# A change to a kernel

A Trainium2 kernel in raw Bass for eight cores. Each change is traced through the code before it is run; then its result is given, and at the end why.

## The inputs

The reference program's inputs, by name, type and shape, before any split over the cores:

~~~text
L0_attn_x: float32 [8, 2048, 1024]
L0_attn_W_in: float32 [1024, 3072]
L0_attn_b_in: float32 [3072]
L0_attn_k0: float32 [1, 1024, 128]
L0_attn_k1: float32 [1, 1024, 128]
L0_attn_gamma: float32 [1024]
L0_attn_beta: float32 [1024]
L0_attn_W_out: float32 [1024, 1024]
L0_attn_b_out: float32 [1024]
L0_ffn_enc_W: float32 [1024, 2048]
L0_ffn_enc_b: float32 [2048]
L0_ffn_s2c_W: float32 [2048, 64]
L0_ffn_s2c_b: float32 [64]
L0_ffn_rW1: float32 [64, 64]
L0_ffn_rb1: float32 [64]
L0_ffn_rW2: float32 [64, 8]
L0_ffn_rb2: float32 [8]
L0_ffn_We1: float32 [8, 64, 1024]
L0_ffn_be1: float32 [8, 1024]
L0_ffn_We2: float32 [8, 1024, 64]
L0_ffn_be2: float32 [8, 64]
L0_ffn_c2s_W: float32 [64, 2048]
L0_ffn_c2s_b: float32 [2048]
L0_ffn_dec_W: float32 [2048, 1024]
L0_ffn_dec_b: float32 [1024]
L0_ffn_ln_g: float32 [1024]
L0_ffn_ln_b: float32 [1024]
~~~

## The kernel

This version passes the check below. Parts that the changes do not touch are left out, as marked.

~~~python
import math
import numpy as np
import concourse.bass as bass
import concourse.mybir as mybir
from concourse.bass_utils import run_bass_kernel_spmd
F32 = mybir.dt.float32
BF16 = mybir.dt.bfloat16
Alu = mybir.AluOpType
Act = mybir.ActivationFunctionType
AX = mybir.AxisListType.X
D = 1024
CH = 128
TQ = 512
NTQ = TQ // CH
class Ticks:
    def __init__(self, nc, known):
        self.nc, self.known = nc, known
        self.sems, self.count, self.value = {}, {}, {}
    def sem(self, name):
        if name not in self.sems:
            self.sems[name] = self.nc.alloc_semaphore(name)
        return self.sems[name]
    def _up(self, by, name, key):
        self.count[name] = self.count.get(name, 0) + by
        assert (name, key) not in self.value, (name, key)
        self.value[name, key] = self.count[name]
        return self.sem(name), by
    def up(self, name, *key):
        return self._up(1, name, key)
    def dma(self, name, *key):
        return self._up(16, name, key)
    def at(self, name, *key):
        if self.known is None:
            return self.sem(name), 1
        return self.sem(name), self.known[name, key]
    def all(self, name):
        return self.sem(name), 1 if self.known is None else self.known[name, "all"]
    def table(self):
        out = dict(self.value)
        for name, n in self.count.items():
            out[name, "all"] = n
        return out
def make_consts():
# ... lines 44 to 46 left out
    F = np.stack([np.cos(ang), np.sin(ang)])
    G = np.stack([np.cos(ang).T, np.sin(ang).T]) / 128.0
# ... lines 49 to 55 left out
SHAPES = [
# ... lines 57 to 70 left out
WEIGHTS = [n for n, _ in SHAPES]
BANK_OF = {1: 0, 6: 0, 7: 0, 4: 0, 2: 1, 5: 2, 3: 2}
OPENS = (1, 2, 5)
T_OF = {4: 3, 5: 0, 6: 1, 7: 2}
B_OF = {1: (0, 0), 2: (1, 0), 3: (1, 1)}
READ_BEFORE = {6: "a", 7: "b", 4: "c", 3: "C22"}
LATE = (2, 3, 0, 1)
NR = 7
K1 = 1024
EPS = 1e-5
def in_turn(n):
    out = [(0, 1)]
    for g in range(n):
        out += [(g, 2), (g, 6), (g, 5), (g, 7)]
        if g + 1 < n:
            out.append((g + 1, 1))
        out += [(g, 4), (g, 3)]
    return out
def side_by_side():
    return [(g, p) for p in (1, 2, 6, 5, 7, 4, 3) for g in range(2)]
def plain_slots():
    return [(i, s, j, th) for i in range(3) for s in range(2) for j in range(2) for th in range(2)]
PROJ = ("v", "x1", "x2")
SPIKES, SPIKE_SLOT = [], []
# ... lines 95 to 98 left out
QUADS = {}
# ... lines 100 to 128 left out
def _build(T, known):
    NQ = T // TQ
    nc = bass.Bass("TRN2", target_bir_lowering=False)
    ticks = Ticks(nc, known)
    up, dma, at, every = ticks.up, ticks.dma, ticks.at, ticks.all
    dx = nc.dram_tensor("x", [T, D], F32, kind="ExternalInput").ap()
    dy = nc.dram_tensor("y", [T, D], F32, kind="ExternalOutput").ap()
    dw = {n: nc.dram_tensor(n, s, F32, kind="ExternalInput").ap() for n, s in SHAPES}
    dcF = nc.dram_tensor("cF", [2, 128, 128], F32, kind="ExternalInput").ap()
    dcG = nc.dram_tensor("cG", [2, 128, 128], F32, kind="ExternalInput").ap()
    dcI = nc.dram_tensor("cI", [128, 128], F32, kind="ExternalInput").ap()
    dcJ = nc.dram_tensor("cJ", [128, 128], F32, kind="ExternalInput").ap()
    tw = nc.dram_tensor("tw", [4 * len(QUADS), 128, K1], F32, kind="Internal").ap()
    zcar = nc.dram_tensor("zcar", [4, 128, 2, 512], F32, kind="Internal").ap()
    gdram = nc.dram_tensor("gdram", [2, 8, 512], F32, kind="Internal").ap()
    def sb(name, p, cols):
        return nc.alloc_sbuf_tensor(name, [p, cols], F32).ap()
# ... lines 146 to 174 left out
    pb = [nc.alloc_psum_tensor("pb%d" % i, [128, 512], F32).ap() for i in range(8)]
    F_R, F_I, G_R, G_I, IDENT, JOIN = (s_cons[:, i * 128:(i + 1) * 128] for i in range(6))
    CHUNKS = chunk_order(NQ)
    SLOT = {key: n for n, key in enumerate(CHUNKS)}
    A_OF = {1: 0, 2: 1, 3: 6, 4: 3, 5: 4, 6: 5, 7: 2}
    A5_OF = {1: 0, 2: 1, 3: 1, 4: 3, 5: 4, 6: 0, 7: 2}
    def operand(kind, pr):
        if kind in PROJ:
            return s_m[:, A_OF[pr] * 1024:][:, 0:1024]
        if kind == "enc":
            return s_r2[:, A_OF[pr] * 1024:][:, 0:1024]
        if kind == "out":
            return s_r2[:, A5_OF[pr] * 1024:][:, 0:1024]
        return s_m[:, A5_OF[pr] * 2048:][:, 0:2048]
    def blk(buf, n, size=1024):
        return buf[:, n * size:(n + 1) * size]
    def v_of(h):
        return s_m[:, 7168:9216] if h == 0 else s_u[:, 0:2048]
    def x1_of(h):
        return s_m[:, 9216:11264] if h == 0 else s_u[:, 2048:4096]
    s_small = s_m[:, 10240:11264]
    def utile(t):
        return s_u[:, t * D:(t + 1) * D]
    def xs(n):
        return s_cv[:, n * 1024:(n + 1) * 1024]
    s_lng, s_lnb, s_decb = xs(2), xs(3), xs(4)
    def cvset(u, m):
        return s_cv[:, (u % 3) * 2048 + m * 512:][:, 0:512]
    def part(bank):
        return bank[:, :].rearrange("p (t c) -> p t c", c=256)
    def tmp(bset, n):
        return s_abc[:, bset * 1536 + n * 512:][:, 0:512]
    def dst(kind, g, th, s):
        if kind == "x2":
            return blk(s_r2, 2 * th + g)[:, s * 512:(s + 1) * 512].rearrange("p (t c) -> p t c", c=256)
        if kind in ("v", "x1"):
            buf = (v_of if kind == "v" else x1_of)(g).rearrange("p (t d) -> p t d", d=512)
            return buf[:, 2 * th:2 * th + 2, s * 256:(s + 1) * 256]
        buf = s_u.rearrange("p (t d) -> p t d", d=D)
        return buf[:, 2 * th:2 * th + 2, g * 512 + s * 256:][:, :, 0:256]
    def bias(kind, g, th, s):
        if kind == "x2":
            return s_b2[:, 4 * g + 2 * s:4 * g + 2 * s + 2].unsqueeze(2).broadcast_to([128, 2, 256])
        if kind in ("v", "x1"):
            col = (0 if kind == "v" else 512) + s * 256
            return s_bias[:, col:col + 256].unsqueeze(1).broadcast_to([128, 2, 256])
        if kind == "out":
            return dst(kind, g, th, s)
        return s_decb[:, g * 512 + s * 256:][:, 0:256].unsqueeze(1).broadcast_to([128, 2, 256])
    def weights(kind):
        if kind in PROJ:
            return dw["L0_attn_W_in"][:, PROJ.index(kind) * D:(PROJ.index(kind) + 1) * D], 1024
        if kind == "out":
            return dw["L0_attn_W_out"], 1024
        if kind == "enc":
            return dw["L0_ffn_enc_W"], 1024
        return dw["L0_ffn_dec_W"], 2048
    def quarter(kind, g, i, j, sub):
        w, k = weights(kind)
        r = i * (k // 2) + sub * 512
        c = g * 512 + j * 256
        return w[r:r + 512, c:c + 256].rearrange("(kc p) m -> p kc m", p=128)
    def as_chunk(ap):
        return ap.rearrange("p (kc m) -> p kc m", m=256)
    def stat(name, t):
        o = (("ln12", "ln3", "ln4", "ln5", "ln6").index(name) * 4 + t) * 24
        return lambda lo, hi: s_st[:, o + lo:o + hi]
    def ksp(cj, part_, h):
        return s_ksp[:, cj * 2048 + part_ * 1024 + h * 512:][:, 0:512]
    lg3 = s_gt[:, 0:32].rearrange("p (t e) -> p t e", e=8)
    pr3 = s_gt[:, 32:64].rearrange("p (t e) -> p t e", e=8)
    mk3 = s_gt[:, 64:96].rearrange("p (t e) -> p t e", e=8)
    M1, M2, S12, REC = (s_gt[:, 96 + 4 * i:100 + 4 * i] for i in range(4))
    MHALF, ZERO = s_half[:, 0:2], s_half[:, 2:3]
    def home(n):
        if n >= 6 and n % 2:
            return [blk(s_m, i) for i in range(4)]
        return [blk(s_hb, i) for i in range(3)] + [s_g]
    def staging(m):
        return s_m[:, 4096 + m * 1024:][:, 0:1024] if m < 3 else blk(s_r2, 6)
    def after_slot(n):
        out = []
        for j in range(NTQ):
            for name, at_ in (("st5", 6 * j + 4), ("ap5", 6 * j + 5), ("st6", 6 * j + 7), ("ap6", 6 * j + 8),
                              ("out", 6 * j + 9)):
                if at_ == n:
                    out.append((name, LATE[j]))
            for name, at_ in (("st12", 6 * j + 1), ("ap12", 6 * j + 2), ("turn0", 6 * j + 3), ("turn1", 6 * j + 4)):
                if at_ == n:
                    out.append((name, j))
        return out
    def per_e(a):
        return a.unsqueeze(2).broadcast_to([128, 4, 8])
    def sync_program(sp):
        def load(key):
            n = SLOT[key]
            kind, s, g, pr, sub = key
            if n >= NR:
                old = CHUNKS[n - NR]
                if old[0] in ("we1", "we2"):
                    sp.wait_ge(*at(old[0], old[1], 8 * old[2] + 7))
                elif old[0] == "dec":
                    sp.wait_ge(*at("mm", *old[:4], old[4]))
                elif old[0] in PROJ and old[1] == 0:
                    sp.wait_ge(*at("mm", old[0], 0, old[2], old[3], 1))
                    sp.wait_ge(*at("tw", old[0], old[2]))
                else:
                    sp.wait_ge(*at("mm", *old[:4], 0))
            buf, sem = s_ring[n % NR], dma("ring%d" % (n % NR), *key)
            if kind == "we1":
                sp.dma_start(buf[:, :], dw["L0_ffn_We1"][2 * g:2 * g + 2].rearrange("e k h -> (e k) h")).then_inc(*sem)
            elif kind == "we2":
                sp.dma_start(buf.rearrange("p (e hc m) -> p e hc m", e=2, m=64),
                             dw["L0_ffn_We2"][2 * g:2 * g + 2].rearrange("e (hc p) m -> p e hc m", p=128)
                             ).then_inc(*sem)
            elif kind in PROJ and s == 0:
                sp.dma_start(as_chunk(buf), quarter(kind, g, pr[0], pr[1], 0)).then_inc(*sem)
            elif pr in B_OF:
                sp.dma_start(as_chunk(buf), quarter(kind, g, *B_OF[pr], sub)).then_inc(*sem)
            else:
                if s == (1 if kind in PROJ else 0):
                    sp.wait_ge(*every("tw_out%d" % QUADS[kind, g, sub]))
                sp.dma_start(buf[:, :], tw[4 * QUADS[kind, g, sub] + T_OF[pr]]).then_inc(*sem)
        def rows(q, t):
            return dx[q * TQ + t * 128:q * TQ + (t + 1) * 128, :]
        def carry_in(a, h, cj):
            sp.wait_ge(*at("spill%d%d" % (h, cj), a - 1))
            if cj == 0:
                if h == 0 and a >= 2:
                    sp.wait_ge(*at("ev", "dec", a - 2, 1, "C12"))
                if h == 1:
                    sp.wait_ge(*at("inv", a, 0, 5))
                    sp.wait_ge(*at("w", a, 0, 6))
                to = s_cv[:, 4096:6144].rearrange("p (m c) -> p m c", c=512)[:, 0:3:2, :]
            else:
                to = s_abc[:, 1536:2560].rearrange("p (m c) -> p m c", c=512)
            sp.dma_start(to, zcar[2 * h + cj]).then_inc(*dma("carry%d%d" % (h, cj), a))
        def bias_in(a, h):
            if a or h:
                sp.wait_ge(*(at("ev", "x1", a, 0, "C12" if a else "C22") if h else at("bout", a - 1, 3)))
            for i in range(2):
                col = i * D + h * 512
                sp.dma_start(s_bias[:, i * 512:(i + 1) * 512],
                             dw["L0_attn_b_in"][col:col + 512].unsqueeze(0).broadcast_to([128, 512])
                             ).then_inc(*dma("bias%d" % i, a, h))
        def gates_in(f, pair):
            if pair == 0:
                sp.wait_ge(*at("gdram", f))
            if pair >= 2:
                sp.wait_ge(*at("o_ev", f, pair - 2))
            elif f:
                sp.wait_ge(*at("o_ev", f - 1, pair + 2))
            else:
                sp.wait_ge(*every("tw_out%d" % QUADS["dec", 0, 0]))
                sp.wait_ge(*every("tw_out%d" % QUADS["dec", 1, 0]))
            for e in range(2):
                row = gdram[f % 2, 2 * pair + e:2 * pair + e + 1, :].broadcast_to([64, 512])
                sp.dma_start(s_g[64 * e:64 * e + 64, (pair % 2) * 512:(pair % 2 + 1) * 512], row
                             ).then_inc(*dma("gates%d" % (pair % 2), f, pair, e))
        for t in range(NTQ):
            sp.dma_start(utile(t), rows(0, t)).then_inc(*dma("x%d" % t, 0))
        for p in range(-1, NQ):
# ... lines 337 to 347 left out
            for h in range(2):
# ... lines 349 to 354 left out
                                    load((PROJ[i], 0, h, (j, s), 0))
                    else:
                        for i, (g, pr) in enumerate(in_turn(3)):
                            if i == 12:
                                carry_in(a, h, 0)
                            if i == 14 and h == 0:
                                gates_in(f, 0)
                                gates_in(f, 1)
                            if i == 8 and h == 1:
                                gates_in(f, 2)
                                gates_in(f, 3)
                            load((PROJ[g], a, h, pr, 0))
                if f >= 0:
                    if a == NQ and h == 0:
                        gates_in(f, 0)
                        gates_in(f, 1)
                    for i in range(2):
                        load(("we1", f, 2 * h + i, 0, 0))
                        load(("we2", f, 2 * h + i, 0, 0))
                    if 1 <= a < NQ:
                        sp.wait_ge(*at("ev", "x2", a, h, "C12"))
                        carry_in(a, h, 1)
                if a == NQ and h == 0:
                    gates_in(f, 2)
                    gates_in(f, 3)
            if f >= 0:
                if a < NQ:
                    sp.wait_ge(*at("gate", a, 0, 3))
                    sp.wait_ge(*at("fwd", a, 0, 7))
                sp.wait_ge(*at("s2c", f))
                sp.dma_start(s_small[0:64, :], dw["L0_ffn_c2s_W"][:, 0:1024]
                             ).then_inc(*dma("c2sw", f, 0))
                sp.dma_start(s_small[64:128, :], dw["L0_ffn_c2s_W"][:, 1024:2048]
                             ).then_inc(*dma("c2sw", f, 1))
            if a < NQ:
                for i, (g, pr) in enumerate(side_by_side()):
                    if i == 3:
                        sp.wait_ge(*at("ev", "x1", a, 1, "C12" if a else "C22"))
                        sp.dma_start(s_bias[:, :], dw["L0_attn_b_out"].unsqueeze(0).broadcast_to([128, 1024])
                                     ).then_inc(*dma("bo", a))
# ... lines 395 to 402 left out
            if f >= 0:
                for i, (g, pr) in enumerate(side_by_side()):
# ... lines 405 to 412 left out
                    if i == 9 and a < NQ:
                        sp.wait_ge(*at("tp_xf", a, 1, 7))
                        for n, (to, name) in enumerate(((s_lng, "L0_ffn_ln_g"), (s_lnb, "L0_ffn_ln_b"))):
                            sp.dma_start(to, dw[name].unsqueeze(0).broadcast_to([128, 1024])).then_inc(*dma("lngb", f, n))
                    for sub in range(2):
                        load(("dec", f, g, pr, sub))
                        if a < NQ and i == 9 and sub == 1:
                            sp.wait_ge(*at("c2s", f, 15))
                            sp.dma_start(s_small.rearrange("p (kc m) -> p kc m", m=64),
                                         dw["L0_ffn_s2c_W"].rearrange("(kc p) m -> p kc m", p=128)
# ... lines 423 to 435 left out
    def tensor_program(pe):
# ... lines 437 to 502 left out
        def turn_xf(a, n):
            t = LATE[n]
            for half in range(2):
                if half == 0:
                    pe.wait_ge(*at("app", "ln4", a, t))
                if n:
                    pe.wait_ge(*at("xf_at", a, LATE[n - 1], half))
                for k in range(4):
                    kc = 4 * half + k
                    pe.transpose(pb[6 + half][:, k * 128:(k + 1) * 128], xs(n)[:, kc * 128:(kc + 1) * 128], IDENT
                                 ).then_inc(*up("tp_xf", a, t, kc))
# ... lines 514 to 526 left out
        def join(f):
            pe.wait_ge(*at("part", f))
            pe.matmul(pb[7][:, :], JOIN, s_tmp[:, :], start=True, stop=True).then_inc(*up("join", f))
        def hidden(f):
            pe.wait_ge(*at("cont", f))
            pe.matmul(pb[6][0:64, :], s_rw1[:, :], s_cont[0:64, :], start=True, stop=True).then_inc(*up("rw1", f))
        def logits(f):
            pe.wait_ge(*at("tanh", f))
            for t in range(NTQ):
                mm = pe.matmul(pb[7][:, t * 8:(t + 1) * 8], s_of[0:64, t * 128:(t + 1) * 128], s_rw2[:, :],
                               start=True, stop=True, skip_group_check=True)
            mm.then_inc(*up("rw2", f))
        def turn_gates(f):
            pe.wait_ge(*at("chosen", f))
            for t in range(NTQ):
                mm = pe.transpose(pb[6][0:8, t * 128:(t + 1) * 128], s_gt[:, t * 8:(t + 1) * 8], IDENT)
            mm.then_inc(*up("gates_tp", f))
# ... lines 544 to 573 left out
        def first_layer(f, n):
            pair, hc = n // 8, n % 8
            c = SLOT["we1", f, pair, 0, 0]
            if hc == 0:
                pe.wait_ge(*at("ring%d" % (c % NR), *CHUNKS[c]))
            if n >= 2:
                pe.wait_ge(*at("relu", f, n - 2))
            for e in range(2):
                mm = pe.matmul(pb[2 * (n % 2) + e][:, :], s_ring[c % NR][64 * e:64 * e + 64, hc * 128:(hc + 1) * 128],
                               s_cont[64 * e:64 * e + 64, :], start=True, stop=True, tile_position=(64 * e, 0))
            mm.then_inc(*up("we1", f, n))
        def second_layer(f, n):
            pair, hc = n // 8, n % 8
            c = SLOT["we2", f, pair, 0, 0]
            if hc == 0:
                pe.wait_ge(*at("ring%d" % (c % NR), *CHUNKS[c]))
                if pair:
                    pe.wait_ge(*at("o_ev", f, pair - 1))
            pe.wait_ge(*at("relu", f, n))
            for e in range(2):
                mm = pe.matmul(pb[6][64 * e:64 * e + 64, :], s_ring[c % NR][:, (e * 8 + hc) * 64:(e * 8 + hc + 1) * 64],
                               blk(s_hb, (n % 3) * 2 + e, 512), start=(hc == 0), stop=(hc == 7),
                               tile_position=(0, 64 * e))
            mm.then_inc(*up("we2", f, n))
        def join_of(f):
            pe.wait_ge(*at("of", f, 3))
            pe.matmul(pb[6][:, :], JOIN, s_of[:, :], start=True, stop=True).then_inc(*up("join_of", f))
        def c2s(f, n):
            if n == 0:
                pe.wait_ge(*at("of2", f))
                pe.wait_ge(*at("c2sw", f, 1))
                if f + 1 < NQ:
                    pe.wait_ge(*at("gate", f + 1, 1, 7))
            else:
                pe.wait_ge(*at("c2s", f, 2 * n - 1))
            for e in range(2):
                mm = pe.matmul(pb[6 + e][:, :], s_small[64 * e:64 * e + 64, n * 128:(n + 1) * 128],
                               s_tmp[64 * e:64 * e + 64, :], start=True, stop=True, tile_position=(64 * e, 0))
            mm.then_inc(*up("c2s_mm", f, n))
        pe.wait_ge(*every("setup"))
        for cj in range(2):
            for c in range(8):
                mm = pe.transpose(pb[2 * cj + c // 4][:, (c % 4) * 128:(c % 4 + 1) * 128],
                                  s_cv[:, cj * 1024 + c * 128:cj * 1024 + (c + 1) * 128], IDENT)
                if c % 4 == 3:
                    mm.then_inc(*up("taps_tp", cj, c // 4))
        for cj in range(2):
            for half in range(2):
                pe.wait_ge(*at("taps_ev", cj, half))
# ... lines 623 to 630 left out
        for p in range(-1, NQ):
            f, a = p, p + 1
            if f >= 0:
                ready = 0
                for n, (g, pr) in enumerate(in_turn(4)):
                    waits = ()
                    if pr == 1:
# ... lines 638 to 640 left out
                        if g < 2:
                            waits = (at("ev", *before, "C21"), at("ev", *before, "C11"), at("ev", *before, "C12"))
                        else:
                            waits = (at("sig", f, g - 2, 1, 0), at("ev", *before, "C11"), at("ev", *before, "C12"))
                    elif g == 0:
                        waits = (at("xfS", f, {6: "S2", 5: "S1", 7: "S3", 3: "S4"}.get(pr, "S1")),)
# ... lines 647 to 784 left out
    def vector_program(dv):
        def evict(kind, s, g, step):
            bset = PROJ.index(kind) % 2 if kind in PROJ else g % 2
            sub = 1 if kind == "dec" else 0
            X, Y, Z = (part(pb[3 * bset + i]) for i in range(3))
# ... lines 790 to 797 left out
                dv.tensor_tensor(kept, X, bias(kind, g, th, c), Alu.add).then_inc(*up("ev", kind, s, g, step))
            elif step == "C21":
                dv.tensor_tensor(to, X, bias(kind, g, th, c), Alu.add).then_inc(*up("ev", kind, s, g, step))
            elif step == "C11":
                dv.tensor_tensor(to, kept, Y, Alu.add).then_inc(*up("ev", kind, s, g, step))
            else:
                dv.tensor_tensor(to, kept, Z, Alu.add).then_inc(*up("ev", kind, s, g, step))
        def evict_enc(f, g, step):
            bset = g % 2
            kept = tmp(bset, {"C11": 0, "C12": 1, "C22": 2}[step])
            bank = pb[3 * bset + (1 if step == "C11" else 2)]
            dv.wait_ge(*at("aev", "enc", f, g, {"C11": "a", "C12": "b", "C22": "c"}[step]))
            dv.wait_ge(*at("mm", "enc", f, g, {"C11": 2, "C12": 3, "C22": 7}[step], 0))
            dv.tensor_tensor(kept, kept, bank[:, :], Alu.add).then_inc(*up("ev", "enc", f, g, step))
        def evict_plain(i, h, s, th):
            kind = PROJ[i]
            dv.wait_ge(*at("mm", kind, 0, h, (1, s), th))
            dv.tensor_tensor(dst(kind, h, th, s), part(pb[2 * s + th]), bias(kind, h, th, s), Alu.add
                             ).then_inc(*up("ev", kind, 0, h, ("C11", "C12", "C21", "C22")[2 * th + s]))
        def stats(name, s, t, src):
            st = stat(name, t)
            dv.bn_stats(st(0, 6), src[:, 0:512])
            dv.bn_stats(st(6, 12), src[:, 512:1024])
            dv.drain()
            dv.bn_aggr(st(12, 14), st(0, 12))
            dv.drain()
            if name == "ln12":
                dv.tensor_scalar(st(15, 16), st(13, 14), 1.0 + EPS, EPS * EPS, Alu.mult, Alu.add)
            dv.tensor_scalar(st(14, 15), st(13, 14), EPS, None, Alu.add)
            dv.tensor_scalar(st(20, 21), st(12, 13), -1.0, None, Alu.mult).then_inc(*up("st_" + name, s, t))
# ... lines 828 to 867 left out
        def gate(a, h, u):
            cj, i = u // 4, u % 4
            dv.wait_ge(*at("inv", a, h, u))
            dv.drain()
            if cj == 0:
                x1 = x1_of(h)[:, i * 512:(i + 1) * 512]
                dv.tensor_tensor(x1, pb[7][:, :], x1, Alu.mult).then_inc(*up("gate", a, h, u))
            else:
                x2 = blk(s_r2, 2 * (i // 2) + h).rearrange("p (c q) -> p c q", q=256)
                x2 = x2[:, :, (i % 2) * 128:(i % 2 + 1) * 128]
                dv.tensor_tensor(x2, pb[7].rearrange("p (c t) -> p c t", t=128), x2, Alu.mult
                                 ).then_inc(*up("gate", a, h, u))
        def weigh(f, pair):
            dv.wait_ge(*at("we2", f, 8 * pair + 7))
            dv.wait_ge(*at("gates%d" % (pair % 2), f, pair, 1))
            gates = s_g[:, (pair % 2) * 512:(pair % 2 + 1) * 512]
            to = s_of if pair == 0 else s_tmp
            dv.drain()
            dv.scalar_tensor_tensor(to[:, :], pb[6][:, :], s_be2[:, pair:pair + 1], gates, Alu.add, Alu.mult
                                    ).then_inc(*up("o_ev", f, pair))
            if pair:
                dv.drain()
                dv.tensor_tensor(s_of[:, :], s_of[:, :], s_tmp[:, :], Alu.add).then_inc(*up("of", f, pair))
        def route(f):
            dv.wait_ge(*at("rw2", f))
            dv.tensor_tensor(lg3, pb[7][:, 0:32].rearrange("p (t e) -> p t e", e=8),
                             s_rb2.unsqueeze(1).broadcast_to([128, 4, 8]), Alu.add)
            dv.drain()
            dv.tensor_reduce(M1, lg3, AX, Alu.max)
            dv.drain()
            dv.tensor_tensor(lg3, lg3, per_e(M1), Alu.subtract).then_inc(*up("shifted", f))
        def choose(f):
# ... lines 900 to 913 left out
            dv.drain()
            dv.tensor_tensor(lg3, pr3, per_e(REC), Alu.mult).then_inc(*up("chosen", f))
        def sums(buf, size, name, key, which, blocks):
            for m in which:
                to, left, right, op = blocks[m]
                dv.drain()
                dv.tensor_tensor(blk(buf, to, size), blk(buf, left, size), blk(buf, right, size), op
                                 ).then_inc(*up(name, key, m))
        SEVEN = {"S1": (4, 2, 3, Alu.add), "S2": (5, 4, 0, Alu.subtract), "S3": (2, 0, 2, Alu.subtract),
                 "S4": (6, 1, 5, Alu.subtract)}
        FIVE = {"S1": (4, 2, 3, Alu.add), "S3": (2, 0, 2, Alu.subtract), "S2": (0, 4, 0, Alu.subtract),
                "S4": (1, 1, 0, Alu.subtract)}
        STEPS = {1: ("a",), 2: ("C11",), 6: ("b",), 5: (), 7: ("c", "C22"), 4: ("C21",), 3: ("C12",)}
        def residual(a, t):
            n = LATE.index(t)
            dv.wait_ge(*at("app", "ln3", a, t))
            dv.wait_ge(*at("xr%d" % n, a))
            dv.tensor_tensor(utile(t), utile(t), xs(n), Alu.add).then_inc(*up("res1", a, t))
            dv.drain()
            stats("ln4", a, t, utile(t))
        for t in range(NTQ):
            dv.wait_ge(*at("x%d" % t, 0))
            stats("ln12", 0, t, utile(t))
        for cj in range(2):
            for half in range(2):
                dv.wait_ge(*at("taps_tp", cj, half))
                dv.tensor_copy(s_cv[:, 2048 + cj * 1024 + half * 512:][:, 0:512], pb[2 * cj + half][:, :]
                               ).then_inc(*up("taps_ev", cj, half))
        for cj in range(2):
            for half in range(2):
                dv.wait_ge(*at("kfwd", cj, half))
                for part_ in range(2):
                    dv.tensor_copy(ksp(cj, part_, half), pb[4 + part_][:, :]).then_inc(*up("kev", cj, half, part_))
        for p in range(-1, NQ):
            f, a = p, p + 1
            if f >= 0:
                for n, (g, pr) in enumerate(in_turn(4)):
# ... lines 951 to 953 left out
                    for what, t in after_slot(n):
                        if f >= 1 and what == "st5":
                            dv.wait_ge(*at("sigd", f - 1, t))
                            stats("ln5", f - 1, t, utile(t))
                        if f >= 1 and what == "st6":
                            dv.wait_ge(*at("aff", f - 1, t))
                            stats("ln6", f - 1, t, utile(t))
                        if a < NQ and what == "st12":
# ... lines 962 to 971 left out
            for h in range(2):
                if a < NQ:
                    for i in range(2):
                        dv.wait_ge(*at("bias%d" % i, a, h))
                if a == 0:
                    if h == 1:
# ... lines 978 to 1052 left out
                            stats("ln3", a, t, utile(t))
                dv.drain()
                for t in (0, 1):
                    stats("ln3", a, t, utile(t))
                for t in (2, 3):
                    residual(a, t)
            if f >= 0:
                dv.wait_ge(*at("decb", f if a < NQ else f - 1))
                for n, (g, pr) in enumerate(side_by_side()):
                    if n == 2:
                        for t in (0, 1):
                            if a < NQ:
                                dv.wait_ge(*at("x1out%d" % t, a))
                                dv.wait_ge(*at("app", "ln4", a, t))
                            else:
                                dv.wait_ge(*at("yout%d" % t, f - 1))
                    if n == 8:
                        for t in (2, 3):
                            if a < NQ:
                                dv.wait_ge(*at("x1out%d" % t, a))
                                dv.wait_ge(*at("app", "ln4", a, t))
                            else:
                                dv.wait_ge(*at("yout%d" % t, f - 1))
# ... lines 1076 to 1080 left out
                    if n == 6 and a < NQ:
                        dv.wait_ge(*at("xf_at", a, LATE[3], 1))
                        if a == 0:
                            for i in range(3):
                                for h in range(2):
                                    dv.wait_ge(*every("tw_out%d" % QUADS[PROJ[i], h, 0]))
                    if 6 <= n <= 9 and a < NQ:
                        sums(s_r2, 1024, "xfS", a, (("S1", "S2", "S3", "S4")[n - 6],), SEVEN)
                    if a == NQ and n == 11:
                        for t in (2, 3):
                            dv.wait_ge(*at("sigd", f, t))
                            stats("ln5", f, t, utile(t))
            else:
                for t in (0, 1):
                    residual(0, t)
                dv.wait_ge(*at("xf_at", 0, LATE[3], 1))
                for i in range(3):
                    for h in range(2):
                        dv.wait_ge(*every("tw_out%d" % QUADS[PROJ[i], h, 0]))
                sums(s_r2, 1024, "xfS", 0, ("S1", "S2", "S3", "S4"), SEVEN)
        f = NQ - 1
        for t in (2, 3):
            dv.wait_ge(*at("aff", f, t))
            stats("ln6", f, t, utile(t))
        for t in (0, 1):
            dv.wait_ge(*at("sigd", f, t))
            stats("ln5", f, t, utile(t))
        for t in (0, 1):
            dv.wait_ge(*at("aff", f, t))
            stats("ln6", f, t, utile(t))
    def scalar_program(ac):
        def normed(name, s, t, to, src, n=0):
            st = stat(name, t)
            ac.wait_ge(*at("rs_" + name, s, t))
            return ac.activation(to, src, Act.Identity, bias=st(18 + n, 19 + n), scale=st(16 + n, 17 + n))
        def xn_turned(a, t, half):
            for k in range(4):
                kc = 4 * half + k
                bank = pb[6 + half] if a == 0 else pb[7]
                to = blk(s_m, 2 * (t // 2) + half)[:, k * 256 + (t % 2) * 128:][:, 0:128]
                ac.wait_ge(*at("tp_xn", a, t, 4 * half + 3))
                ac.activation(to, bank[:, k * 128:(k + 1) * 128], Act.Identity, bias=s_bA[:, kc:kc + 1],
                              scale=s_gA[:, kc:kc + 1]).then_inc(*up("xn_at", a, t, kc))
        def xf_turned(a, n):
            t = LATE[n]
            for half in range(2):
                to = blk(s_r2, 2 * (t // 2) + half).rearrange("p (c q) -> p c q", q=256)
                to = to[:, :, (t % 2) * 128:(t % 2 + 1) * 128]
                ac.wait_ge(*at("tp_xf", a, t, 4 * half + 3))
                ac.copy(to, pb[6 + half].rearrange("p (c t) -> p c t", t=128)).then_inc(*up("xf_at", a, t, half))
        def kept_enc(f, g, step):
            n = {"a": 0, "b": 1, "c": 2}[step]
            ac.wait_ge(*at("mm", "enc", f, g, {"a": 1, "b": 6, "c": 7}[step], 0))
            ac.copy(tmp(g % 2, n), pb[3 * (g % 2)][:, :]).then_inc(*up("aev", "enc", f, g, step))
        def spikes(f, g, th, s):
# ... lines 1136 to 1140 left out
            else:
                ac.wait_ge(*at("ev", "enc", f, g, {(0, 0): "C11", (1, 1): "C22", (0, 1): "C12"}[th, s]))
                src = tmp(g % 2, {(0, 0): 0, (1, 1): 2, (0, 1): 1}[th, s])
            if n >= 6:
# ... lines 1145 to 1149 left out
            act.then_inc(*up("sig", f, g, th, s))
        def relu(f, n):
            pair, hc = n // 8, n % 8
            ac.wait_ge(*at("we1", f, n))
            if n >= 3:
                ac.wait_ge(*at("we2", f, n - 3))
            for e in range(2):
                m = (2 * pair + e) * 8 + hc
                act = ac.activation(blk(s_hb, (n % 3) * 2 + e, 512), pb[2 * (n % 2) + e][:, :], Act.Relu,
                                    bias=s_be1[:, m:m + 1])
            act.then_inc(*up("relu", f, n))
        def spikes_c2s(f, n):
            ac.wait_ge(*at("c2s_mm", f, n))
            to = s_m[:, 0:8192].rearrange("p (th kh q) -> p th kh q", th=2, kh=2)
            for e in range(2):
                ac.activation(to[:, :, e, n * 256:(n + 1) * 256], part(pb[6 + e]), Act.Sigmoid,
                              bias=s_c2sb[:, 8 * e + n:8 * e + n + 1]).then_inc(*up("c2s", f, 2 * n + e))
        def rows(q, t):
            return dy[q * TQ + t * 128:q * TQ + (t + 1) * 128, :]
        def store_x1(a, t):
            ac.wait_ge(*at("res1", a, t))
            ac.dma_start(rows(a, t), utile(t)).then_inc(*dma("x1out%d" % t, a))
        def z_of(a, t):
            ac.wait_ge(*at("z%d" % t, a))
            normed("ln12", a, t, utile(t), utile(t)).then_inc(*up("app", "z", a, t))
        def sigmoid_dec(f, t):
            ac.wait_ge(*at("ev", "dec", f, 1, "C21" if t >= 2 else "C12"))
            ac.activation(utile(t), utile(t), Act.Sigmoid, bias=ZERO).then_inc(*up("sigd", f, t))
        def route(f):
            ac.wait_ge(*at("rw1", f))
            ac.activation(s_of[0:64, :], pb[6][0:64, :], Act.Tanh, bias=s_rb1[:, 0:1]).then_inc(*up("tanh", f))
            ac.wait_ge(*at("shifted", f))
            ac.activation(s_gt[:, 32:64], s_gt[:, 0:32], Act.Exp, bias=ZERO).then_inc(*up("exp", f))
        def content(f):
            ac.wait_ge(*at("s2c", f))
            ac.copy(s_tmp[:, :], pb[6][:, :]).then_inc(*up("part", f))
            ac.wait_ge(*at("join", f))
            ac.activation(s_cont[:, :], pb[7][:, :], Act.Identity, bias=s_s2cb[:, 0:1]).then_inc(*up("cont", f))
        def gates_out(f):
            ac.wait_ge(*at("gates_ev", f))
            ac.dma_start(gdram[f % 2], s_tmp[0:8, :]).then_inc(*dma("gdram", f))
        def load(dst_, src, sem):
            ac.dma_start(dst_, src).then_inc(*dma(sem, dst_.tensor.name, dst_.offset))
        load(s_cons[:, 0:256].rearrange("p (s b) -> p s b", b=128), dcF.rearrange("s p b -> p s b"), "setup")
# ... lines 1194 to 1200 left out
        for t in range(NTQ):
            normed("ln12", 0, t, utile(t), utile(t), 1).then_inc(*up("app", "xn", 0, t))
        ac.wait_ge(*every("setup2"))
        for t in range(NTQ):
            for half in range(2):
                xn_turned(0, t, half)
        for p in range(-1, NQ):
            f, a = p, p + 1
            if f >= 0:
                for n, (g, pr) in enumerate(in_turn(4)):
                    if f == 0 and n == 0:
                        for m in range(2):
                            ac.wait_ge(*every("tw_out%d" % QUADS["dec", m, 0]))
                            ac.wait_ge(*every("tw_out%d" % QUADS["dec", m, 1]))
                    if pr == 1:
                        kept_enc(f, g, "a")
# ... lines 1217 to 1227 left out
                    for what, t in after_slot(n):
                        if f >= 1 and what == "st5":
                            sigmoid_dec(f - 1, t)
                        if f >= 1 and what == "ap5":
                            normed("ln5", f - 1, t, utile(t), utile(t)).then_inc(*up("app", "ln5", f - 1, t))
                        if f >= 1 and what == "ap6":
                            normed("ln6", f - 1, t, utile(t), utile(t)).then_inc(*up("app", "ln6", f - 1, t))
                        if a < NQ and what == "ap12":
                            normed("ln12", a, t, xs(t % 2), xs(t % 2), 1).then_inc(*up("app", "xn", a, t))
                        if a < NQ and what in ("turn0", "turn1"):
                            xn_turned(a, t, int(what[4]))
# ... lines 1239 to 1260 left out
                ac.copy(s_tmp[:, :], pb[6][:, :]).then_inc(*up("of2", f))
                for n in range(8):
                    spikes_c2s(f, n)
            if a < NQ:
                for t in LATE:
                    normed("ln3", a, t, utile(t), utile(t)).then_inc(*up("app", "ln3", a, t))
                for t in LATE:
                    store_x1(a, t)
                    normed("ln4", a, t, xs(LATE.index(t)), utile(t)).then_inc(*up("app", "ln4", a, t))
                for n in range(4):
                    xf_turned(a, n)
        f = NQ - 1
        for t in (2, 3):
            sigmoid_dec(f, t)
        for t in (2, 3):
            normed("ln5", f, t, utile(t), utile(t)).then_inc(*up("app", "ln5", f, t))
        for t in (2, 3):
            normed("ln6", f, t, utile(t), utile(t)).then_inc(*up("app", "ln6", f, t))
        for t in (0, 1):
            sigmoid_dec(f, t)
        for t in (0, 1):
            normed("ln5", f, t, utile(t), utile(t)).then_inc(*up("app", "ln5", f, t))
        for t in (0, 1):
            normed("ln6", f, t, utile(t), utile(t)).then_inc(*up("app", "ln6", f, t))
    def gpsimd_program(gp):
        ORDER = [("out", g, 0) for g in range(2)] + [("enc", g, 0) for g in range(4)]
        ORDER += [("dec", g, j) for g in range(2) for j in range(2)]
        def sum_load(n):
            kind, g, sub = ORDER[n]
            if n == 7:
                gp.wait_ge(*at("mm", "x2", 0, 1, (1, 1), 1))
            for m, (i, j) in enumerate(((0, 0), (0, 1), (1, 0), (1, 1))):
                gp.dma_start(as_chunk(home(n)[m]), quarter(kind, g, i, j, sub)).then_inc(*dma("tw_in%d" % (n >= 6 and n % 2), n, m))
        def sum_part(n, m):
# ... lines 1295 to 1306 left out
        def sum_store(n):
            b11, b12, b21, b22 = home(n)
            quad = QUADS[ORDER[n]]
            gp.drain()
            for m, src in enumerate((b11, b22, b12, b21)):
                gp.dma_start(tw[4 * quad + m], src).then_inc(*dma("tw_out%d" % quad, m))
        def reuse(n):
            gp.wait_ge(*every("tw_out%d" % QUADS[ORDER[n]]))
        def power(name, s, t):
            st = stat(name, t)
            k = 2 if name == "ln12" else 1
            gp.wait_ge(*at("st_" + name, s, t))
            gp.tensor_tensor(st(16, 16 + k), st(14, 14 + k), MHALF[:, 0:k], Alu.pow)
            gp.drain()
            gp.tensor_tensor(st(18, 18 + k), st(16, 16 + k), st(20, 21).broadcast_to([128, k]), Alu.mult
                             ).then_inc(*up("rs_" + name, s, t))
        def combine(a, h, u):
# ... lines 1324 to 1327 left out
            if a == 0 and i == 0:
                gp.tensor_tensor(m2, m2, m3, Alu.add).then_inc(*up("w", a, h, u))
                return
            gp.tensor_tensor(m2, m2, m3, Alu.add)
# ... lines 1332 to 1345 left out
        def add_bout(a, t):
            gp.wait_ge(*at("app", "z", a, t))
            gp.wait_ge(*at("bo", a))
            gp.tensor_tensor(utile(t), utile(t), s_bias[:, :], Alu.add).then_inc(*up("bout", a, t))
        def affine(f, t):
            fl = f if f + 1 < NQ else f - 1
            gp.wait_ge(*at("app", "ln5", f, t))
            gp.wait_ge(*at("lngb", fl, 1))
            gp.tensor_tensor(utile(t), utile(t), s_lng, Alu.mult)
            gp.drain()
            gp.tensor_tensor(utile(t), utile(t), s_lnb, Alu.add).then_inc(*up("aff", f, t))
        def store_y(f, t):
            gp.wait_ge(*at("app", "ln6", f, t))
            gp.wait_ge(*at("x1out%d" % t, f))
            gp.dma_start(dy[f * TQ + t * 128:f * TQ + (t + 1) * 128, :], utile(t), accum_op=Alu.add
                         ).then_inc(*dma("yout%d" % t, f))
        def sum_dec(f, m):
            to, left, right, op = {"S1": (4, 2, 3, Alu.add), "S3": (2, 0, 2, Alu.subtract),
                                   "S2": (0, 4, 0, Alu.subtract), "S4": (1, 1, 0, Alu.subtract)}[m]
            gp.drain()
            for half in range(2):
                to_, left_, right_ = (blk(s_m, x, 2048)[:, half * 1024:(half + 1) * 1024] for x in (to, left, right))
                sum_ = gp.tensor_tensor(to_, left_, right_, op)
            sum_.then_inc(*up("dS", f, m))
        def load(dst_, src):
            gp.dma_start(dst_, src, allow_slow_non_contiguous=True).then_inc(*dma("setup2", dst_.tensor.name, dst_.offset))
# ... lines 1372 to 1416 left out
        for p in range(-1, NQ):
# ... lines 1418 to 1455 left out
            if f >= 0:
                gp.wait_ge(*at("c2s", f, 15))
                sum_dec(f, "S1")
            if a < NQ:
                for t in LATE:
                    power("ln4", a, t)
            if f >= 0:
                sum_dec(f, "S3")
                gp.wait_ge(*at("mm", "dec", f, 1, 1, 1))
                sum_dec(f, "S2")
                gp.wait_ge(*at("mm", "dec", f, 1, 2, 1))
                sum_dec(f, "S4")
        f = NQ - 1
        for ts in ((2, 3), (0, 1)):
            for t in ts:
                power("ln5", f, t)
            for t in ts:
                affine(f, t)
            for t in ts:
                power("ln6", f, t)
            for t in ts:
                store_y(f, t)
    with nc.Block() as block:
        block.tensor(tensor_program)
        block.vector(vector_program)
        block.scalar(scalar_program)
        block.gpsimd(gpsimd_program)
        block.sync(sync_program)
    return nc, ticks.table()
def build_nc(T):
    _, table = _build(T, None)
    return _build(T, table)[0]
_CACHE = {}
def kernel(**inputs):
    x = np.ascontiguousarray(np.asarray(inputs["L0_attn_x"], dtype=np.float32))
    B, T, D_ = x.shape
# ... lines 1492 to 1502 left out
~~~

## The check

Each version is built for the chip and then run in the instruction-level simulator with its race detector on. The run must end, and the outputs must be finite and agree with the reference within bounds. A version can fail by a data race, a semaphore race, a deadlock, NaN or inf, wrong values, a read of memory that it has not written, or a refusal by the build. The simulator fills memory that was never written with NaN and refuses most reads of bytes that still belong to an earlier tile.

## Change 1, to the kernel above

~~~diff
--- before.py
+++ after.py
@@ -252,6 +252,8 @@
         return [blk(s_hb, i) for i in range(3)] + [s_g]
     def staging(m):
         return s_m[:, 4096 + m * 1024:][:, 0:1024] if m < 3 else blk(s_r2, 6)
+    def c2s_bank(f, n, e):
+        return 3 * (n % 2) + e if f + 1 == NQ else 6 + e
     def after_slot(n):
         out = []
         for j in range(NTQ):
@@ -364,19 +366,22 @@
                                 gates_in(f, 2)
                                 gates_in(f, 3)
                             load((PROJ[g], a, h, pr, 0))
-                if f >= 0:
-                    if a == NQ and h == 0:
-                        gates_in(f, 0)
-                        gates_in(f, 1)
+                if 0 <= f < NQ - 1:
                     for i in range(2):
                         load(("we1", f, 2 * h + i, 0, 0))
                         load(("we2", f, 2 * h + i, 0, 0))
-                    if 1 <= a < NQ:
+                    if a >= 1:
                         sp.wait_ge(*at("ev", "x2", a, h, "C12"))
                         carry_in(a, h, 1)
-                if a == NQ and h == 0:
-                    gates_in(f, 2)
-                    gates_in(f, 3)
+            if f == NQ - 1:
+                for pair in range(4):
+                    load(("we1", f, pair, 0, 0))
+                    if pair == 3:
+                        gates_in(f, 0)
+                        gates_in(f, 1)
+                        gates_in(f, 2)
+                    load(("we2", f, pair, 0, 0))
+                gates_in(f, 3)
             if f >= 0:
                 if a < NQ:
                     sp.wait_ge(*at("gate", a, 0, 3))
@@ -604,10 +609,12 @@
                 pe.wait_ge(*at("c2sw", f, 1))
                 if f + 1 < NQ:
                     pe.wait_ge(*at("gate", f + 1, 1, 7))
+            elif f + 1 < NQ:
+                pe.wait_ge(*at("c2s", f, 2 * n - 1))
             else:
-                pe.wait_ge(*at("c2s", f, 2 * n - 1))
+                pe.wait_ge(*(at("c2s", f, 2 * n - 3) if n >= 2 else at("relu", f, 31)))
             for e in range(2):
-                mm = pe.matmul(pb[6 + e][:, :], s_small[64 * e:64 * e + 64, n * 128:(n + 1) * 128],
+                mm = pe.matmul(pb[c2s_bank(f, n, e)][:, :], s_small[64 * e:64 * e + 64, n * 128:(n + 1) * 128],
                                s_tmp[64 * e:64 * e + 64, :], start=True, stop=True, tile_position=(64 * e, 0))
             mm.then_inc(*up("c2s_mm", f, n))
         pe.wait_ge(*every("setup"))
@@ -931,6 +938,28 @@
             dv.tensor_tensor(utile(t), utile(t), xs(n), Alu.add).then_inc(*up("res1", a, t))
             dv.drain()
             stats("ln4", a, t, utile(t))
+        def last_part_stats(q):
+            f = NQ - 1
+            for t in (0, 1):
+                u, st = utile(t), stat("ln5", t)
+                for k in {0: (0,), 1: (1, 2), 3: (3,)}[q]:
+                    dv.wait_ge(*at("sigq", f, t, 2 if k == 3 else k))
+                    dv.bn_stats(stat("ln3", t)(6 * k, 6 * k + 6), u[:, 256 * k:256 * k + 256])
+                if q == 3:
+                    dv.drain()
+                    dv.bn_aggr(st(12, 14), stat("ln3", t)(0, 24))
+                    dv.drain()
+                    dv.tensor_scalar(st(14, 15), st(13, 14), EPS, None, Alu.add)
+                    dv.tensor_scalar(st(20, 21), st(12, 13), -1.0, None, Alu.mult).then_inc(*up("st_ln5", f, t))
+        def last_affine(t):
+            f, st, u = NQ - 1, stat("ln5", t), utile(t)
+            dv.wait_ge(*at("rs_ln5", f, t))
+            dv.wait_ge(*at("lngb", f - 1, 1))
+            dv.scalar_tensor_tensor(u, u, st(20, 21), s_lng, Alu.add, Alu.mult)
+            dv.drain()
+            dv.scalar_tensor_tensor(u, u, st(16, 17), s_lnb, Alu.mult, Alu.add)
+            dv.drain()
+            stats("ln6", f, t, u)
         for t in range(NTQ):
             dv.wait_ge(*at("x%d" % t, 0))
             stats("ln12", 0, t, utile(t))
@@ -1090,6 +1119,11 @@
                         for t in (2, 3):
                             dv.wait_ge(*at("sigd", f, t))
                             stats("ln5", f, t, utile(t))
+                        last_part_stats(0)
+                    if a == NQ and n == 12:
+                        for t in (2, 3):
+                            last_affine(t)
+                        last_part_stats(1)
             else:
                 for t in (0, 1):
                     residual(0, t)
@@ -1098,16 +1132,9 @@
                     for h in range(2):
                         dv.wait_ge(*every("tw_out%d" % QUADS[PROJ[i], h, 0]))
                 sums(s_r2, 1024, "xfS", 0, ("S1", "S2", "S3", "S4"), SEVEN)
-        f = NQ - 1
-        for t in (2, 3):
-            dv.wait_ge(*at("aff", f, t))
-            stats("ln6", f, t, utile(t))
+        last_part_stats(3)
         for t in (0, 1):
-            dv.wait_ge(*at("sigd", f, t))
-            stats("ln5", f, t, utile(t))
-        for t in (0, 1):
-            dv.wait_ge(*at("aff", f, t))
-            stats("ln6", f, t, utile(t))
+            last_affine(t)
     def scalar_program(ac):
         def normed(name, s, t, to, src, n=0):
             st = stat(name, t)
@@ -1162,7 +1189,7 @@
             ac.wait_ge(*at("c2s_mm", f, n))
             to = s_m[:, 0:8192].rearrange("p (th kh q) -> p th kh q", th=2, kh=2)
             for e in range(2):
-                ac.activation(to[:, :, e, n * 256:(n + 1) * 256], part(pb[6 + e]), Act.Sigmoid,
+                ac.activation(to[:, :, e, n * 256:(n + 1) * 256], part(pb[c2s_bank(f, n, e)]), Act.Sigmoid,
                               bias=s_c2sb[:, 8 * e + n:8 * e + n + 1]).then_inc(*up("c2s", f, 2 * n + e))
         def rows(q, t):
             return dy[q * TQ + t * 128:q * TQ + (t + 1) * 128, :]
@@ -1270,16 +1297,20 @@
                 for n in range(4):
                     xf_turned(a, n)
         f = NQ - 1
+        def sigmoid_part(t, q, lo, hi, *done):
+            ac.wait_ge(*at("ev", "dec", f, *done))
+            u = utile(t)[:, lo:hi]
+            ac.activation(u, u, Act.Sigmoid, bias=ZERO).then_inc(*up("sigq", f, t, q))
         for t in (2, 3):
             sigmoid_dec(f, t)
-        for t in (2, 3):
-            normed("ln5", f, t, utile(t), utile(t)).then_inc(*up("app", "ln5", f, t))
+        for t in (0, 1):
+            sigmoid_part(t, 0, 0, 256, 0, "C11")
+        for t in (0, 1):
+            sigmoid_part(t, 1, 256, 768, 0, "C12")
         for t in (2, 3):
             normed("ln6", f, t, utile(t), utile(t)).then_inc(*up("app", "ln6", f, t))
         for t in (0, 1):
-            sigmoid_dec(f, t)
-        for t in (0, 1):
-            normed("ln5", f, t, utile(t), utile(t)).then_inc(*up("app", "ln5", f, t))
+            sigmoid_part(t, 2, 768, 1024, 1, "C12")
         for t in (0, 1):
             normed("ln6", f, t, utile(t), utile(t)).then_inc(*up("app", "ln6", f, t))
     def gpsimd_program(gp):
@@ -1470,8 +1501,6 @@
             for t in ts:
                 power("ln5", f, t)
             for t in ts:
-                affine(f, t)
-            for t in ts:
                 power("ln6", f, t)
             for t in ts:
                 store_y(f, t)
~~~

### Trace

1. The hunks, in order.
 - `c2s_bank(f, n, e)`: a new name for PSUM banks. It gives 0, 1, 3, 4 in the last frame (`f + 1 == NQ`) and 6, 7 otherwise.
 - `sync_program`: for `f == NQ - 1` the we1/we2 loads move out of the `h` loop, and `gates_in` is placed later. Ring slots, `s_g` and the `gates0`/`gates1` semaphores are touched.
 - `c2s` on the tensor queue: new banks, and for the last frame waits on `relu` 31 or `c2s` 2n-3.
 - `last_part_stats(q)` and `last_affine(t)` are new on the vector queue. They use `stat("ln3")`, `stat("ln5")`, `utile(t)` and the new semaphore `sigq`.
 - The vector loop calls them at n = 11 and n = 12, and the tail is replaced.
 - `spikes_c2s` reads `c2s_bank`.
 - The scalar tail gains `sigmoid_part` with `sigq`; the `ln5` applications go.
 - The gpsimd tail loses `affine`.

2. Loads of the last frame. The old order for a = NQ was we1 0, we2 0, we1 1, we2 1 at h = 0, then pairs 2 and 3 at h = 1. The new loop over `pair` gives the same eight in the same order, so agreement with `CHUNKS` is unchanged for these loads (`chunk_order` is partly left out). For f < NQ-1, a = f+1 lies in 1..NQ-1, so `a >= 1` equals the old `1 <= a < NQ`.

3. Could the late gates stall the ring? Pair 3's we1 reuses the slot of the chunk seven back, the one before we1 0, so it asks for nothing from this frame's experts. `gates_in(f, 2)` waits for `o_ev` of pair 0, which needs `we2` 7 and gates 0. The chunks for those are loaded earlier and gates 0 is issued just before. Then we2 3 reuses we1 0's slot and waits for `we1` 7, already implied. `gates_in(f, 3)` waits for `o_ev` 1, which needs pairs 0 and 1 only. No cycle. On `gates0`, pair 2's DMAs start after `o_ev` 0, which waited for pair 0's second DMA, so the two sets are not in flight together.

4. c2s banks. For n = 0 the banks are 0 and 1, for n = 1 they are 3 and 4, for n = 2 again 0 and 1. Before n = 0 the queue waits `of2`, and `second_layer(f, 31)` has already waited on `relu` 31 on the same queue, so relu's reads of banks 0 to 3 are over. n = 2 waits `c2s` 1, the second read of n = 0; n = 7 waits `c2s` 11, the second read of n = 5. The counts fit two-deep alternation. The two row tiles (`tile_position=(64 * e, 0)`) write different banks, as the Trainium skill's PSUM page demands for different row tiles.

5. Could the first dec products overwrite banks that the scalar engine still reads? The last reads are n = 6 (banks 0, 1; keys 12, 13) and n = 7 (banks 3, 4; keys 14, 15). Dec product 1 takes operand block 0, whose last columns are written by key 14; that covers banks 0 and 3. Product 2 takes block 1 with last write key 15, covering banks 1 and 4. Correct operand waits therefore also protect the banks; the wait lines themselves are left out. Bank 4's older reader, the enc `C11` eviction, feeds `spikes`, whose output s2c consumes; those lines are left out as well.

6. Scratch in `stat("ln3", t)`. Four bn_stats results at 6k..6k+6 fill 0..24, exactly the block's 24 columns. The earlier ln3 values were last read by the scalar engine's `normed("ln3")`, and `residual` on the vector queue waited on `app` ln3 for every t. Free.

7. What the sigmoid parts cover. For dec, `dst` puts the block (th, s) of group g at columns g*512 + s*256. Rows t = 0, 1 thus hold g0 C11 at 0:256, g0 C12 at 256:512, g1 C11 at 512:768 and g1 C12 at 768:1024. Part 0 waits ev (0, C11). Part 1 covers 256:768 and waits ev (0, C12); g1 C11 came earlier in `side_by_side` (index 3 against 12) on the one semaphore `ev`. Part 2 covers 768:1024 and waits ev (1, C12). The data are final in each case.

8. Values of `sigq`. The scalar queue runs part 0 for t = 0, 1 (values 1, 2), part 1 (3, 4), then `normed("ln6")` for t = 2, 3, then part 2 (5, 6).

9. Vector queue at n = 11. The pair is (1, 4) and its step is C21, so `sigd` for t = 2, 3 can be met. `last_part_stats(0)` has k = 0 and waits `sigq` key 0, values 1 and 2. Part 0 needs only ev (0, C11), index 2. This closes.

10. Vector queue at n = 12. The pair is (0, 3), step C12 of g = 0. `last_affine(2)` and `(3)` wait `rs_ln5`, which gpsimd's `power` produces after `st_ln5` from n = 11; `lngb` for f-1 is an old load. `scalar_tensor_tensor` has a [128,1] scalar and SBUF operands all starting at partition 0, with drains between dependent steps. The result (u - mean)*g*rstd + b is the old arithmetic reordered.

11. Then `last_part_stats(1)` with k in (1, 2). The line is `dv.wait_ge(*at("sigq", f, t, 2 if k == 3 else k))`. For t = 0, k = 1 it asks key 1, value 3: part 1 needs ev (0, C12), done at n = 12. For k = 2 the expression yields key 2, not key 1, so the wait is for value 5. Are columns 512:768 written by part 2? No, part 1 writes them; but the wait names part 2.

12. Can value 5 arrive? It is raised by `sigmoid_part(0, 2, 768, 1024, 1, "C12")`, which first does `ac.wait_ge(*at("ev", "dec", f, 1, "C12"))`. That increment comes from the eviction of (g, pr) = (1, 3), since `STEPS[3]` is `("C12",)`, and (1, 3) is index 13 of `side_by_side`. The vector queue is still inside n = 12. The exact eviction lines are left out (`evict` and the loop's call), yet the pair for n = 12 is (0, 3), which gives only g = 0's C12. The vector queue is in order, so the eviction at n = 13 cannot pass the wait. Vector waits for scalar, scalar waits for vector: a closed cycle on every schedule.

13. Remaining places. In the tail, k = 3 asks key 2, the right part. Gpsimd's `power("ln5")` for t = 0, 1 and `power("ln6")` follow increments that `last_part_stats(3)` and `last_affine` would supply. `store_y` waits `app` ln6. No one waits any longer on `app` ln5 or `aff` for the last frame. These add nothing ahead of step 12.

14. Weighing. The bank move, the load order and the scratch reuse close as far as printed. The k = 2 wait for a sigmoid part that depends on the next eviction of the same queue is certain, and stops the last frame before any output of rows 0 and 1. The forecast is a deadlock.

Verdict before the run: it deadlocks (chance of passing: 3 in 100).

### Result

The version deadlocked.

~~~text
DeadlockException: Deadlock detected!
simulate(): machine quiescent with 5 timeline(s) still parked — deadlock:
  Core 0: DVE waits for ACT, ACT waits for DVE.
  Core 0: DVE is stuck at I-9335 (EventSemaphore, just before kernel.py:947): sigq (Sem195) is 4 and must be >= 5. ACT I-10985 (Activation, kernel.py:1303) would add 1, but comes 1 instruction after I-10984, where ACT is stuck; 1 more instruction would add to it.
  Core 0: ACT is stuck at I-10984 (EventSemaphore, just before kernel.py:1303): ev (Sem113) is 309 and must be >= 310. DVE I-9343 (TensorTensor, kernel.py:811) would add 1, but comes 8 instructions after I-9335, where DVE is stuck.
  Core 0: SP is stuck at I-13357 (EventSemaphore, just after kernel.py:295): yout0 (Sem191) is 48 and must be >= 64. PL I-12108 (DMACopy, kernel.py:1391) would add 16, but comes 18 instructions after I-12090, where PL is stuck.
  Core 0: PE is stuck at I-13372 (EventSemaphore, just after kernel.py:465): barrier_Pool_Activation_PE_DVE_SP_release (Sem97) is 0 and must be >= 1. PL I-13379 (EventSemaphore) would add 4, but comes 25 instructions after I-12090, where PL is stuck.
  Core 0: PL is stuck at I-12090 (EventSemaphore, just before kernel.py:1350): st_ln5 (Sem188) is 14 and must be >= 15. DVE I-9350 (TensorScalarPtr, kernel.py:953) would add 1, but comes 15 instructions after I-9335, where DVE is stuck; 1 more instruction would add to it.
~~~

## Trying a fix

Steps 11 and 12 found this: DVE at line 947 needs `sigq` 5 and sees 4; ACT at 1303 needs `ev` 310, raised eight DVE instructions later. Columns 512:768 belong to part 1, so k = 2 must name key 1; k = 3 keeps key 2.

~~~diff
--- before.py
+++ after.py
@@ -944,5 +944,5 @@
                 u, st = utile(t), stat("ln5", t)
                 for k in {0: (0,), 1: (1, 2), 3: (3,)}[q]:
-                    dv.wait_ge(*at("sigq", f, t, 2 if k == 3 else k))
+                    dv.wait_ge(*at("sigq", f, t, (k + 1) // 2))
                     dv.bn_stats(stat("ln3", t)(6 * k, 6 * k + 6), u[:, 256 * k:256 * k + 256])
                 if q == 3:
~~~

The expression maps k = 0, 1, 2, 3 to parts 0, 1, 1, 2, so n = 12 asks only for values 3 and 4, and `sigq` already stands at 4. No count or buffer changes, and each wait still follows the sigmoid that wrote the columns. Rows 2 and 3 are already past their normalization on ACT and PL. The remaining risk is a race or wrong value in the tail for rows 0 and 1, which has not yet run. Chance of passing: 90 in 100.

The patched version passed the check.

The run confirms that key 1 for k = 2 breaks the cycle and that the rows 0 and 1 tail ends with right values and no race reported; the patched version was not run on a chip. The patch cures the fault. It leaves k = 0, 1 and 3 as they were and gives up no part of the change: part 1's statistics still start at n = 12. The printed code shows no second place to mend.

## Why change 1 failed

The rule comes from the code and the message: an increment queued behind a wait on the same engine cannot satisfy that wait, neither directly nor through another engine that needs the increment first.

Before the change, the vector queue waited for the last frame's `sigd` of rows 0 and 1 only in its tail, after the whole `side_by_side()` loop, so every eviction that a sigmoid needs was already ahead of the wait. Moving part of the statistics to n = 12 removed that protection and made the choice of part decisive.

A chip would hang too; the Trainium skill's page Debugging Trainium Hangs names unsatisfiable semaphore waits as a cause of hangs.

The trace in hindsight. The forecast was right. Steps 11 and 12 decided it and hold: the awaited value is raised only after the eviction at n = 13, while the vector queue stands at n = 12. Step 8's counts, 1 to 6, recount correctly.

Steps 4 and 5 rested partly on left-out lines (the dec operand waits, `spikes`), and step 12 on the left-out call of `evict`, which the message places behind the wait. The failing run reported no race over the banks of step 5; the patched version keeps the same banks and passed the check. Step 13 named no second fault, and none appeared in the patched version.

To carry over. When a stage is split into parts with their own semaphore keys, map each consumer slice to the part that writes its columns, and check that the awaited part does not depend on work queued later on the consumer's own engine.
